# A change to a kernel

A Trainium2 kernel in raw Bass. Each change is traced through the code before it is run; then its result is given, and at the end why.

## The inputs

The reference program's inputs, by name, type and shape:

~~~text
x: float32 [16, 128, 256]
ctx_512: float32 [16, 128, 64]
L0_attn_conv_w: float32 [8192, 1, 4]
L0_attn_w_qkv: float32 [256, 8192]
L0_attn_w_z: float32 [256, 4096]
L0_attn_w_b: float32 [256, 32]
L0_attn_w_a: float32 [256, 32]
L0_attn_w_out: float32 [4096, 256]
L0_attn_dt_bias: float32 [32]
L0_attn_A_log: float32 [32]
L0_attn_norm_w: float32 [128]
L0_ffn_Wr: float32 [256, 7]
L0_ffn_br: float32 [7]
L0_ffn_gate_bias: float32 [7]
L0_ffn_Wup: float32 [7, 256, 256]
L0_ffn_bup: float32 [7, 256]
L0_ffn_Wgate: float32 [7, 256, 256]
L0_ffn_bgate: float32 [7, 256]
L0_ffn_Wdown: float32 [7, 256, 256]
L0_ffn_bdown: float32 [7, 256]
L0_ffn_Wsu: float32 [256, 256]
L0_ffn_bsu: float32 [256]
L0_ffn_Wsg: float32 [256, 256]
L0_ffn_bsg: float32 [256]
L0_ffn_Wsd: float32 [256, 256]
L0_ffn_bsd: float32 [256]
~~~

## The kernel

This version passes the check below. Parts that the changes do not touch are left out, as marked.

~~~python
import concourse.bass as bass
from concourse import mybir
from contextlib import ExitStack
B, S, H = 16, 128, 256
HV, HK = 32, 16
NSTEP = 4 * HK
LAG3, LAG4 = 8, 9
EARLY = 5
SLOTS = 9
RING = 12
NT = NSTEP + LAG4
NEG = -1.0e30
C_ONE, C_NW, C_M2, C_MQ, C_M1, C_PH, C_MH = 0, 1, 2, 3, 7, 9, 13
C_NK, C_R2, C_SK, C_NQ, C_SS, C_RR, C_XS = 24, 32, 144, 48, 96, 112, 128
C_DT, C_AL = 144, 176
W_KQ, W_V, W_Z = 0, 512, 1024
Q_BUP, Q_BGT, Q_WR, Q_BR, Q_GB, Q_W8, Q_MK = 0, 16, 32, 48, 56, 64, 72
Q_ST, Q_AG, Q_RS = 96, 192, 224
Q_MX, Q_RC, Q_XO = 256, 288, 320
Q_G, Q_BG, Q_F1, Q_F2, Q_T, Q_S, Q_P = 576, 608, 640, 672, 704, 736, 768
Q_ST2, Q_AG2, Q_RS2 = 832, 844, 848
XB, UB, SB = 4096, 16384, 17408
INV_OPS = 39
SEMS = """ld_x ld_small ld_kq ld_v ld_z ld_wo0 ld_wo1 ld_rows0 ld_rows1 ld_ctx ld_c st_rows st_out
st_x ld_xb st_t st_tn ld_tt ld_ta tn
cst idn xt_ps x_raw x_hi x_lo ba_ps ab pre sp gcum gt_ps
hi_kq lo_kq hi_v lo_v hi_z lo_z wo_scaled
kq_proj kq_tap3 kq_conv kq_silu sq norms nk r2 sk kq_mm kqs bp
dec dec_exp inv
ti_init zeros u1 u1_sb t64 t64_sb tt64 tt64_sb u2 u2_sb tt128 tt128_sb
z_mm z_silu v_proj v_tap3 v_conv v_silu v_tr vv d_mm delta o_mm og ss xs rr on on_tr on_T out_mm y_add
ln_s ln_a ln_v ln_pow x1 cc bias_tr bias_T ctx_rep x1_tr x1_T kb
score smax exp w_tr wt_act wt_dve pv att ln0 pow0 ln1 pow1
x2_tr x2_T gate_mm route route_exp p_tr p_T bias_mm y_bias
up u gate g_silu glu down y_exp""".split()
MIXED = ("s0 v5 s1 v6 ua0 v7 s2 s3 r2 ua1 s4 s5 ub0 s6 s7 ub1 r0 n ga0 ga1 r3 w0 w1 gb0 gb1 r1 w2 w3 r4 da0 w4 v0 "
# ... lines 37 to 58 left out
def decoder_layer(nc, x, ctx_kv, conv_w, w_qkv, w_z, w_b, w_a, w_out, dt_bias, a_log, norm_w,
# ... lines 60 to 63 left out
    ALU = mybir.AluOpType
    ACT = mybir.ActivationFunctionType
    AX = mybir.AxisListType
    st = ExitStack()
    with st:
        width = {}
        def sb(name, *dims):
            n = 1
            for d in dims:
                n *= d
            t = st.enter_context(nc.sbuf_tensor(name, [128, n], f32))
            width[name] = n
            return t
        def at(t, off, dims, p0=0, pn=128):
            w = width[t.name]
            return bass.AP(t, p0 * w + off, [[w, pn]] + [list(d) for d in dims])
        PS = [st.enter_context(nc.psum_tensor(f"ps{i}", [128, 512], f32)) for i in range(8)]
        for i in range(8):
            width[PS[i].name] = 512
        def ps(i, off=0, dims=((1, 512),), p0=0, pn=128):
            return at(PS[i], off, dims, p0, pn)
        sem = {k: st.enter_context(nc.semaphore("s_" + k)) for k in SEMS}
        sem_e = [st.enter_context(nc.semaphore(f"s_ld_e{e8}")) for e8 in range(8)]
        ld_rows = [sem["ld_rows0"], sem["ld_rows1"]]
        ld_wo = [sem["ld_wo0"], sem["ld_wo1"]]
        scratch = nc.dram_tensor("decay_rows", [HV, B, S], f32).ap()
        x_scr = nc.dram_tensor("x_blocks", [2, 4, 32, 32, 32], f32).ap()
        tt_scr = nc.dram_tensor("tt_blocks", [2, 4, 32, 32, 32], f32).ap()
        tn_scr = nc.dram_tensor("tn_blocks", [2, 4, 32, 32, 32], f32).ap()
        Y = sb("Y", B, H)
        BP = sb("BP", SLOTS, 8, 2, 128)
        TTF = sb("TTF", 8, 128)
        TA = sb("TA", 8, 64)
        U1 = sb("U1", 8, 32)
        U2 = sb("U2", 8, 64)
        WO = sb("WO", 2, 2, 256)
        EB = sb("EB", 2, 2, 4, 128)
        A1 = sb("A1", 2, 4, 128)
        A2 = sb("A2", 2, 4, 128)
        SQ = sb("SQ", 4, 2, 128)
        SZ = sb("SZ", 2, 4, 2, 128)
        DL = sb("DL", 8, 128)
        X = sb("X", 32, 32)
        TI = sb("TI", 32, 32)
        TM = sb("TM", 1024)
        UT = sb("UT", 256)
        HJ = sb("HJ", B, HV)
        CW = sb("CW", 64, 4)
        IDN = sb("IDN", 128)
        TRI = sb("TRI", 128)
        SM = sb("SM", 208)
        with ExitStack() as first:
            def sbr(name, n, dt=f32r):
                t = first.enter_context(nc.sbuf_tensor(name, [128, n], dt))
                width[name] = n
                return t
            XH, XL = sbr("XH", 4096), sbr("XL", 4096)
            WH, WL = sbr("WH", 1536), sbr("WL", 1536)
            WR = sbr("WR", 1536, f32)
            VV = sbr("VV", 1024, f32)
        KB = sb("KB", 32, 128)
        SC = sb("SC", 32, 128)
        WT = sb("WT", 32, 128)
        full = [[1, 1024]]
        idn = at(IDN, 0, [[1, 128]])
        one = at(SM, C_ONE, [[1, 1]])
        pr8 = range(8)
        def q(off, dims, p0=0, pn=128):
            return at(A1, off, dims, p0, pn)
        def kq_buf(n):
            return A2 if n < 6 and n % 2 else A1
        def z_half(m, i):
            return at(SZ, (m % 2) * 1024 + i * 512, [[1, 512]])
        def slot(n, off, dims, p0=0, pn=128):
            return at(BP, (n % SLOTS) * 2048 + off, dims, p0, pn)
        def y_row(b):
            return at(Y, b * 256, [[1, 256]])
        def x2_buf(g):
            return (A2, SZ)[g % 2]
        def u_buf(idx, off, dims):
            return at(BP, UB + off, dims) if idx % 2 == 0 else at(DL, off, dims)
        def s_buf(idx, off, dims):
            return at(SQ, off, dims) if idx % 2 == 0 else at(BP, SB + off, dims)
        def we(e8, part):
            return XB + e8 * 1536 + part * 512
        with nc.Block() as block:
            @block.sync
            def _(sp):
# ... lines 152 to 155 left out
                sp.dma_start(at(CW, 0, [[4, 64], [1, 4]]),
                             conv_w.rearrange("(t p) o k -> p t (o k)", p=128)).then_inc(sem["ld_small"], 16)
                sp.dma_start(at(SM, C_NW, [[1, 1]]), norm_w.rearrange("(p o) -> p o", o=1)).then_inc(sem["ld_small"], 16)
                sp.dma_start(at(SM, C_DT, [[1, 32]]),
                             dt_bias.rearrange("(o n) -> o n", o=1).broadcast_to([128, 32])).then_inc(sem["ld_small"], 16)
                sp.dma_start(at(SM, C_AL, [[1, 32]]),
                             a_log.rearrange("(o n) -> o n", o=1).broadcast_to([128, 32])).then_inc(sem["ld_small"], 16)
                def load_kq(hk):
                    if hk:
                        sp.wait_ge(sem["lo_kq"], hk)
                    for i, c in enumerate((HK * 128 + hk * 128, hk * 128)):
                        sp.dma_start(at(WR, W_KQ + i * 128, [[256, 2], [1, 128]]),
                                     w_qkv[:, c:c + 128].rearrange("(k p) n -> p k n", p=128)).then_inc(sem["ld_kq"], 16)
                def load_v(hk):
                    c = 2 * HK * 128 + 2 * hk * 128
                    if hk:
                        sp.wait_ge(sem["lo_v"], hk)
                    sp.dma_start(at(WR, W_V, [[256, 2], [1, 256]]),
                                 w_qkv[:, c:c + 256].rearrange("(k p) n -> p k n", p=128)).then_inc(sem["ld_v"], 16)
                def load_z(hk):
                    if hk:
                        sp.wait_ge(sem["lo_z"], hk)
                    else:
                        sp.wait_ge(sem["ba_ps"], 2)
                    sp.dma_start(at(WR, W_Z, [[256, 2], [1, 256]]),
                                 w_z[:, hk * 256:hk * 256 + 256].rearrange("(k p) n -> p k n", p=128)).then_inc(sem["ld_z"], 16)
                def load_wo(hk):
                    if hk >= 2:
                        sp.wait_ge(sem["out_mm"], 2 * (4 * (hk - 2) + 3) + 2)
                    sp.dma_start(at(WO, (hk % 2) * 512, [[256, 2], [1, 256]]),
                                 w_out[hk * 256:hk * 256 + 256, :].rearrange("(v p) n -> p v n", p=128)).then_inc(ld_wo[hk % 2], 16)
                def store_x(n):
                    j, g = divmod(n, 4)
                    sp.wait_ge(sem["bp"], 2 * n + 2)
                    if j >= 2:
                        sp.wait_ge(sem["ld_xb"], 16 * (j - 1))
                    for c in range(4):
                        sp.dma_start(x_scr[j % 2, c, 8 * g:8 * g + 8].rearrange("i s t -> s i t"),
                                     slot(n, 32 * c, [[256, 8], [1, 32]], 32 * c, 32)).then_inc(sem["st_x"], 16)
                def load_x(j):
                    sp.wait_ge(sem["st_x"], 256 * (j + 1))
                    if j:
                        sp.wait_ge(sem["inv"], INV_OPS * j)
                    sp.dma_start(at(X, 0, full), x_scr[j % 2].rearrange("c i s t -> (c i) (s t)")).then_inc(sem["ld_xb"], 16)
                def store_t(j):
                    sp.wait_ge(sem["inv"], INV_OPS * (j + 1))
                    if j >= 2:
                        sp.wait_ge(sem["ld_tt"], 256 * (j - 1))
                    sp.dma_start(tt_scr[j % 2].rearrange("c i s t -> (c i) (s t)"), at(TI, 0, full)).then_inc(sem["st_t"], 16)
                    sp.wait_ge(sem["tn"], j + 1)
                    if j >= 2:
                        sp.wait_ge(sem["ld_ta"], 192 * (j - 1))
                    sp.dma_start(tn_scr[j % 2].rearrange("c i s t -> (c i) (s t)"), at(TM, 0, full)).then_inc(sem["st_tn"], 16)
                def load_ta(m):
                    j, g = divmod(m, 4)
                    if g == 0:
                        sp.wait_ge(sem["st_tn"], 16 * (j + 1))
                    if m:
                        sp.wait_ge(sem["u2"], m)
                    for c, off in enumerate((0, 32, 0)):
                        sp.dma_start(at(TA, off, [[64, 8], [1, 32]], 32 * c, 32),
                                     tn_scr[j % 2, c, 8 * g:8 * g + 8].rearrange("i s t -> s i t")).then_inc(sem["ld_ta"], 16)
                def load_tt(m):
                    j, g = divmod(m, 4)
                    if g == 0:
                        sp.wait_ge(sem["st_t"], 16 * (j + 1))
                    if m:
                        sp.wait_ge(sem["d_mm"], 2 * m)
                    else:
                        sp.wait_ge(sem["zeros"], 1)
                    for c in range(4):
                        sp.dma_start(at(TTF, 32 * c, [[128, 8], [1, 32]], 32 * c, 32),
                                     tt_scr[j % 2, c, 8 * g:8 * g + 8].rearrange("i s t -> s i t")).then_inc(sem["ld_tt"], 16)
                def load_rows(n):
                    hk, g = divmod(n, 4)
                    if n >= 2:
                        sp.wait_ge(sem["bp"], 2 * (n - 2) + 2)
                    for v in range(2):
                        h = 2 * hk + v
                        sp.dma_start(at(EB, (n % 2) * 1024 + v * 512, [[1, 512]]),
                                     scratch[h:h + 1, 4 * g:4 * g + 4, :].rearrange("o b t -> o (b t)").broadcast_to([128, 512])
                                     ).then_inc(ld_rows[n % 2], 16)
# ... lines 238 to 277 left out
                        sp.wait_ge(sem["kq_mm"], 2 * NSTEP)
                        sp.wait_ge(sem["bp"], 2 * NSTEP)
# ... lines 280 to 302 left out
            def _(pool):
                cst = sem["cst"]
                def select(ap, pattern, base, cm, fill, op, then):
                    pool.wait_ge(cst, then - 1)
                    pool.affine_select(out=ap, in_=ap, compare_op=op, fill=fill, base=base, pattern=pattern,
                                       channel_multiplier=cm).then_inc(cst, 1)
                def split_lo(name, off, j):
                    pool.wait_ge(sem["hi_" + name], j + 1)
                    pool.tensor_tensor(at(WL, off, [[1, 512]]), at(WR, off, [[1, 512]]), at(WH, off, [[1, 512]]).bitcast(f32),
                                       ALU.subtract).then_inc(sem["lo_" + name], 1)
                def scale_wo(hk):
                    w = at(WO, (hk % 2) * 512, [[1, 512]])
                    pool.wait_ge(ld_wo[hk % 2], 16 * (hk // 2 + 1))
                    if hk == 0:
                        pool.wait_ge(sem["ld_small"], 96)
                    pool.tensor_scalar(w, w, at(SM, C_NW, [[1, 1]]), 1.0, ALU.mult, ALU.mult).then_inc(sem["wo_scaled"], 1)
                def decay(n):
                    hk, g = divmod(n, 4)
# ... lines 321 to 325 left out
                    pool.tensor_tensor(ap3, ap3, at(HJ, 4 * g * 32 + 2 * hk, [[1, 2], [32, 4], [0, 128]]),
                                       ALU.add).then_inc(sem["dec"], 1)
                    ap2 = at(EB, o, [[128, 8], [1, 128]])
                    pool.wait_ge(sem["dec"], 2 * n + 1)
                    pool.affine_select(out=ap2, in_=ap2, compare_op=ALU.is_ge, fill=NEG, base=0, pattern=[[0, 8], [1, 128]],
                                       channel_multiplier=-1).then_inc(sem["dec"], 1)
                def block_keys(b):
                    for hf in range(2):
                        pool.wait_ge(sem["x1_T"], 2 * b + 2)
                        if b:
                            pool.wait_ge(sem["score"], 8 * b)
                        else:
                            pool.wait_ge(sem["d_mm"], 2 * NSTEP)
                            pool.wait_ge(sem["cc"], 3)
                        pool.tensor_tensor(at(KB, hf * 2048, [[128, 16], [1, 128]]),
                                           at(X, 512 + (b % 2) * 256 + hf * 128, [[0, 16], [1, 128]]),
                                           q(Q_MK, [[1, 16], [0, 128]]), ALU.mult).then_inc(sem["kb"], 1)
                pool.memset(idn, 0.0).then_inc(cst, 1)
                select(idn, [[-1, 128]], 0, 1, 1.0, ALU.not_equal, 2)
                pool.memset(at(TRI, 0, [[1, 128]]), 1.0).then_inc(cst, 1)
                select(at(TRI, 0, [[1, 128]]), [[1, 128]], 0, -1, 0.0, ALU.is_ge, 4)
                pool.memset(one, 1.0).then_inc(cst, 1)
                pool.memset(at(SM, C_M2, [[1, 1]]), 1.0).then_inc(cst, 1)
                select(at(SM, C_M2, [[1, 1]]), [[0, 1]], -64, 1, 0.0, ALU.is_ge, 7)
                pool.memset(at(SM, C_PH, [[1, 4]]), 0.5).then_inc(cst, 1)
                pool.memset(at(SM, C_MH, [[1, 8]]), -0.5).then_inc(cst, 1)
                pool.wait_ge(cst, 9)
                split_lo("kq", W_KQ, 0)
                split_lo("v", W_V, 0)
                scale_wo(0)
                for n in range(NT):
# ... lines 357 to 359 left out
                    if n % 4 == 3 and n + 1 < NSTEP:
                        split_lo("kq", W_KQ, n // 4 + 1)
                    if s1:
                        buf = kq_buf(n)
                        pool.wait_ge(sem["kq_silu"], n + 1)
                        if n:
                            pool.wait_ge(sem["bp"], 2 * n)
                        pool.tensor_tensor(at(SQ, 0, full), at(buf, 0, full), at(buf, 0, full), ALU.mult).then_inc(sem["sq"], 1)
                        pool.wait_ge(sem["nk"], 2 * n + 1)
                        if n >= 8:
                            pool.wait_ge(sem["vv"], 4 * (n - 8) + 4)
                        pool.tensor_tensor(at(SM, C_SK + (n % 8) * 4, [[1, 4]]), at(SM, C_NK, [[1, 4]]),
                                           at(SM, C_PH, [[1, 4]]), ALU.pow).then_inc(sem["sk"], 1)
                    if sv and vn % 4 == 3 and vn + 1 < NSTEP:
                        split_lo("v", W_V, vn // 4 + 1)
# ... lines 375 to 385 left out
                    if s3:
                        xs, rr, szp = at(SM, C_XS, [[1, 8]]), at(SM, C_RR, [[1, 8]]), at(SZ, (m % 2) * 1024, [[128, 8], [1, 128]])
                        xs2 = at(SM, C_XS, [[2, 4], [1, 2]])
                        pool.wait_ge(sem["ss"], m + 1)
                        pool.tensor_scalar(xs, at(SM, C_SS, [[1, 8]]), 1.0 / 128, 1.0, ALU.mult, ALU.mult).then_inc(sem["xs"], 1)
                        pool.wait_ge(sem["xs"], 2 * m + 1)
                        pool.wait_ge(sem["nk"], 2 * m + 2)
                        pool.tensor_tensor(xs2, xs2, at(SM, C_NQ + (m % RING) * 4, [[1, 4], [0, 2]]), ALU.add).then_inc(sem["xs"], 1)
                        pool.wait_ge(sem["xs"], 2 * m + 2)
                        pool.tensor_tensor(rr, xs, at(SM, C_MH, [[1, 8]]), ALU.pow).then_inc(sem["rr"], 1)
                        pool.wait_ge(sem["rr"], m + 1)
                        pool.tensor_tensor(szp, szp, at(SM, C_RR, [[1, 8], [0, 128]]), ALU.mult).then_inc(sem["on"], 1)
                    if NSTEP - 4 <= k < NSTEP:
                        g = k % 4
# ... lines 400 to 402 left out
                    if m == NSTEP - 2:
                        mk = q(Q_MK, [[1, 16]])
                        pool.wait_ge(sem["bp"], 2 * NSTEP)
                        pool.memset(at(EB, 8, [[9, 128]]), 1.0)
                        pool.wait_ge(sem["kq_mm"], 2 * NSTEP)
                        pool.memset(mk, 1.0).then_inc(sem["cc"], 1)
                        pool.wait_ge(sem["cc"], 1)
# ... lines 410 to 421 left out
                for kind, a, i in mixed_steps():
# ... lines 423 to 428 left out
                    elif kind == "f":
                        for b in range(4 * a, 4 * a + 4):
                            rs = q(Q_RS2 + 50 + b % 4, [[1, 1]])
                            pool.wait_ge(sem["ln1"], 4 * b + 3)
                            pool.tensor_tensor(rs, rs, at(SM, C_MH, [[1, 1]]), ALU.pow).then_inc(sem["pow1"], 1)
            @block.scalar
            def _(act):
                def split_hi(name, off, j):
                    act.wait_ge(sem["ld_" + name], (32 if name == "kq" else 16) * (j + 1))
                    if j and name == "kq":
                        act.wait_ge(sem["kq_proj"], 8 * j)
                    if j and name == "v":
                        act.wait_ge(sem["v_proj"], 8 * j)
                    if j and name == "z":
                        act.wait_ge(sem["z_mm"], 8 * j)
                    act.activation(at(WH, off, [[1, 512]]), at(WR, off, [[1, 512]]), ACT.Copy).then_inc(sem["hi_" + name], 1)
                def kq_tap3(n):
                    back = n - 2 if n < 6 else n - 1
                    if back >= 0:
                        act.wait_ge(sem["kq_mm"], 2 * back + 2)
                    if n == 0:
                        act.wait_ge(sem["ld_small"], 96)
                    for i, tile in enumerate((HK + n // 4, n // 4)):
                        act.wait_ge(sem["kq_proj"], 2 * n + 1 + i)
                        act.activation(at(kq_buf(n), i * 512, [[1, 512]]), ps(i), ACT.Copy,
                                       scale=at(CW, tile * 4 + 3, [[1, 1]])).then_inc(sem["kq_tap3"], 1)
                def decay_exp(n):
                    act.wait_ge(sem["dec"], 2 * n + 2)
                    act.activation(at(EB, (n % 2) * 1024, full), at(EB, (n % 2) * 1024, full), ACT.Exp).then_inc(sem["dec_exp"], 1)
                def x1_T(b):
                    act.wait_ge(sem["x1_tr"], b + 1)
                    if b >= 2:
                        act.wait_ge(sem["score"], 8 * (b - 1))
                    if b == 0:
                        act.wait_ge(sem["inv"], INV_OPS * HK)
                    act.activation(at(X, (b % 2) * 256, [[1, 256]]), ps(4, 0, [[1, 256]]), ACT.Copy,
                                   scale=8.0 ** -0.5).then_inc(sem["x1_T"], 1)
                    if b >= 2:
                        act.wait_ge(sem["kb"], 2 * (b - 1))
                    act.activation(at(X, 512 + (b % 2) * 256, [[1, 256]]), ps(4, 256, [[1, 256]]), ACT.Copy).then_inc(sem["x1_T"], 1)
# ... lines 469 to 494 left out
                        act.wait_ge(sem["kq_conv"], 6 * n + 6)
                        act.activation(at(kq_buf(n), 0, full), at(kq_buf(n), 0, full), ACT.Silu).then_inc(sem["kq_silu"], 1)
# ... lines 497 to 501 left out
                                       ACT.Copy).then_inc(sem["t64_sb"], 1)
# ... lines 503 to 517 left out
                        act.wait_ge(sem["r2"], n + 1)
                        for b in range(4):
                            act.wait_ge(sem["kq_mm"], 2 * n + 1 + b // 2)
                            act.activation(at(SQ, b * 256, [[1, 256]]), ps(2 + b // 2, (b % 2) * 256, [[1, 256]]), ACT.Copy,
                                           scale=at(SM, C_R2 + b, [[1, 1]])).then_inc(sem["kqs"], 1)
# ... lines 523 to 548 left out
                        act.wait_ge(sem["sk"], vn + 1)
# ... lines 550 to 616 left out
            def _(dve):
                def tap(name, n, buf, tiles, s):
                    for i, tile in enumerate(tiles):
                        acc = at(buf, i * 512 + s, [[128, 4], [1, 128 - s]])
                        if s == 1:
                            dve.wait_ge(sem[name + "_tap3"], 2 * n + 1 + i)
                        else:
                            dve.wait_ge(sem[name + "_conv"], 6 * n + 2 * (s - 2) + i + 1)
                        dve.scalar_tensor_tensor(acc, ps(i, 0, [[128, 4], [1, 128 - s]]), at(CW, tile * 4 + 3 - s, [[1, 1]]), acc,
                                                 ALU.mult, ALU.add).then_inc(sem[name + "_conv"], 1)
                def kq_tap(n, s):
                    tap("kq", n, kq_buf(n), (HK + n // 4, n // 4), s)
                def v_tap(n, s):
                    tap("v", n, A2, (32 + 2 * (n // 4), 33 + 2 * (n // 4)), s)
# ... lines 631 to 700 left out
                def pump(count):
                    while count and under_way:
                        said = next(under_way[0], "over")
                        if said == "over":
                            under_way.pop(0)
                        else:
                            count -= 1
# ... lines 708 to 710 left out
                        dve.wait_ge(sem["kq_mm"], 2 * NSTEP)
# ... lines 712 to 721 left out
                def apply_x1(g):
                    dve.wait_ge(sem["ln_pow"], g + 1)
                    for b in range(4 * g, 4 * g + 4):
                        dve.tensor_scalar(y_row(b), y_row(b), q(Q_AG + 2 * b, [[1, 1]]), q(Q_RS + b, [[1, 1]]),
                                          ALU.subtract, ALU.mult).then_inc(sem["x1"], 1)
                def norm_rows(b, stats, aggr, rs, ln, power):
                    dve.bn_stats(q(stats, [[1, 6]]), y_row(b)).then_inc(ln, 1)
                    dve.wait_ge(ln, 4 * b + 1)
                    dve.bn_aggr(q(aggr, [[1, 2]]), q(stats, [[1, 6]])).then_inc(ln, 1)
                    dve.wait_ge(ln, 4 * b + 2)
                    dve.tensor_scalar(q(rs, [[1, 1]]), q(aggr + 1, [[1, 1]]), 1e-5, None, ALU.add).then_inc(ln, 1)
                    dve.wait_ge(power, b + 1)
                    dve.tensor_scalar(y_row(b), y_row(b), q(aggr, [[1, 1]]), q(rs, [[1, 1]]), ALU.subtract,
                                      ALU.mult).then_inc(ln, 1)
# ... lines 736 to 748 left out
                for half in range(2):
                    dve.wait_ge(sem["ba_ps"], half + 1)
                    dve.tensor_scalar(at(SZ, half * 512, [[64, 8], [1, 32]]), ps(half, 0, [[64, 8], [1, 32]]), -1.0, None,
                                      ALU.mult).then_inc(sem["ab"], 1)
                    dve.tensor_tensor(at(SZ, half * 512 + 32, [[64, 8], [1, 32]]), ps(half, 32, [[64, 8], [1, 32]]),
                                      at(SM, C_DT, [[0, 8], [1, 32]]), ALU.add).then_inc(sem["ab"], 1)
                pre, spl = sem["pre"], sem["sp"]
                tm, az, lnx, tiny = at(TM, 0, full), at(SZ, 1024, full), at(X, 0, full), at(DL, 0, full)
                dve.wait_ge(pre, 2)
                dve.tensor_scalar(tm, az, 1.0, None, ALU.add).then_inc(spl, 1)
                dve.wait_ge(pre, 4)
                dve.tensor_scalar(tm, tm, -1.0, None, ALU.add).then_inc(spl, 1)
                dve.wait_ge(spl, 2)
                dve.tensor_scalar(tiny, tm, 0.0, None, ALU.is_equal).then_inc(spl, 1)
                dve.wait_ge(spl, 3)
                dve.tensor_tensor(tm, tm, tiny, ALU.add).then_inc(spl, 1)
                dve.tensor_tensor(lnx, lnx, tiny, ALU.add).then_inc(spl, 1)
                dve.wait_ge(spl, 4)
                dve.reciprocal(tm, tm).then_inc(spl, 1)
                dve.wait_ge(spl, 5)
                dve.tensor_tensor(az, az, lnx, ALU.mult).then_inc(spl, 1)
                dve.wait_ge(spl, 7)
                dve.tensor_tensor(az, az, tm, ALU.mult).then_inc(spl, 1)
                dve.wait_ge(spl, 8)
                dve.scalar_tensor_tensor(at(SZ, 0, full), at(SZ, 0, full), 0.0, az, ALU.max, ALU.add).then_inc(spl, 1)
                dve.wait_ge(spl, 9)
                dve.scalar_tensor_tensor(at(TM, 0, [[32, 16], [1, 32]]), at(SZ, 32, [[64, 16], [1, 32]]), -1.0,
                                         at(SM, C_AL, [[0, 16], [1, 32]]), ALU.mult, ALU.mult).then_inc(spl, 1)
                dve.wait_ge(sem["gcum"], 1)
                dve.tensor_copy(at(TM, 512, [[1, 512]]), ps(2)).then_inc(spl, 1)
                dve.wait_ge(spl, 11)
                dve.scalar_tensor_tensor(at(HJ, 0, [[32, 16], [1, 32]]), at(TM, 512, [[32, 16], [1, 32]]), -1.0,
                                         at(SZ, 0, [[64, 16], [1, 32]]), ALU.mult, ALU.subtract).then_inc(spl, 1)
                dve.wait_ge(sem["gt_ps"], 1)
                dve.tensor_copy(at(X, 0, [[1, 512]]), ps(3)).then_inc(spl, 1)
                kq_tap(0, 1)
                for n in range(NT):
# ... lines 786 to 792 left out
                    if s3:
                        dve.wait_ge(sem["u1"], m + 1)
                        for i in range(2):
                            dve.tensor_scalar(at(U1, 0, [[1, 256]], 32 + 64 * i, 32), ps(6 + i, 0, [[1, 256]], 32 + 64 * i, 32),
                                              -1.0, None, ALU.mult).then_inc(sem["u1_sb"], 1)
                    if s1:
                        if n > EARLY or n == 0:
                            kq_tap(n, 3)
                            pump(rate)
                        if n < EARLY:
                            for s in (1, 2, 3):
                                kq_tap(n + 1, s)
                                pump(rate)
                    pump(3 * rate)
                    if s3:
                        dve.wait_ge(sem["tt64"], m + 1)
                        for i in range(2):
                            dve.tensor_copy(at(TTF, 32 + 64 * i, [[128, 8], [1, 32]], 64 * i, 32),
                                            ps(6 + i, 0, [[32, 8], [1, 32]], 64 * i, 32)).then_inc(sem["tt64_sb"], 1)
                    if n % 4 == 3:
                        pump(1000)
# ... lines 814 to 816 left out
                    if s3:
                        if k > NSTEP - 4:
                            apply_x1(k % 4 - 1)
                    if sv:
                        v_tap(vn, 1)
                        pump(rate)
                    if s1:
                        dve.wait_ge(sem["norms"], n + 1)
                        if n:
                            dve.wait_ge(sem["sk"], n)
                        dve.tensor_scalar(at(SM, C_NK, [[1, 4]]), ps(6, 0, [[1, 4]]), 1e-6, None, ALU.add).then_inc(sem["nk"], 1)
                        dve.tensor_scalar(at(SM, C_NQ + (n % RING) * 4, [[1, 4]]), ps(6, 4, [[1, 4]]), 1e-6, 128e-6, ALU.add,
                                          ALU.mult).then_inc(sem["nk"], 1)
                        dve.wait_ge(sem["nk"], 2 * n + 1)
                        if n:
                            dve.wait_ge(sem["kqs"], 4 * n)
                        dve.reciprocal(at(SM, C_R2, [[1, 4]]), at(SM, C_NK, [[1, 4]])).then_inc(sem["r2"], 1)
                    if sv:
                        v_tap(vn, 2)
                        pump(rate)
                    pump(rate)
                    if s3:
                        dve.wait_ge(sem["tt128"], m + 1)
                        dve.tensor_copy(at(TTF, 64, [[128, 8], [1, 64]], 0, 64),
                                        ps(6, 0, [[64, 8], [1, 64]], 0, 64)).then_inc(sem["tt128_sb"], 1)
                    if sv:
                        v_tap(vn, 3)
                        pump(rate)
                    if s1:
                        dve.wait_ge(sem["kqs"], 4 * n + 4)
                        dve.wait_ge(sem["dec_exp"], n + 1)
                        if n >= SLOTS:
                            dve.wait_ge(sem["o_mm"], 2 * (n - SLOTS) + 2)
                        for v in range(2):
                            dve.tensor_tensor(slot(n, v * 256, [[512, 4], [128, 2], [1, 128]]),
                                              at(SQ, 0, [[256, 4], [128, 2], [1, 128]]),
                                              at(EB, (n % 2) * 1024 + v * 512, [[128, 4], [0, 2], [1, 128]]),
                                              ALU.mult).then_inc(sem["bp"], 1)
                    if k == NSTEP - 1:
                        apply_x1(2)
                    if s4:
                        for i in range(2):
                            yo = at(Y, (4 * (k % 4) + 2 * i) * 256, [[1, 512]])
                            dve.wait_ge(sem["out_mm"], 2 * k + 1 + i)
                            if k >= 4:
                                dve.wait_ge(sem["y_add"], 2 * (k - 4) + 1 + i)
                            dve.tensor_tensor(yo, yo, ps(7 - i), ALU.add).then_inc(sem["y_add"], 1)
                            pump(2 * rate)
                    if s3:
                        dve.wait_ge(sem["z_silu"], 2 * m + 2)
                        for i in range(2):
                            dve.wait_ge(sem["o_mm"], 2 * m + 1 + i)
                            dve.tensor_tensor(z_half(m, i), z_half(m, i), ps(6 + i), ALU.mult).then_inc(sem["og"], 1)
                    if EARLY <= n and n + 1 < NSTEP:
                        kq_tap(n + 1, 1)
# ... lines 872 to 881 left out
                def r(off):
                    return q(off, [[8, 4], [1, 7]])
                def rb(off):
                    return q(off, [[1, 4], [0, 7]])
                def top(f, c):
# ... lines 887 to 890 left out
                    dve.wait_ge(rt, c + 2)
                    dve.tensor_tensor(r(Q_T), r(Q_T), q(Q_W8, [[0, 4], [1, 7]]), ALU.mult).then_inc(rt, 1)
                    dve.wait_ge(rt, c + 3)
                    dve.tensor_reduce(q(Q_S, [[1, 4]]), r(Q_T), AX.X, ALU.max).then_inc(rt, 1)
# ... lines 895 to 898 left out
                for kind, a, i in mixed_steps():
# ... lines 900 to 941 left out
                    elif kind == "r2":
# ... lines 943 to 947 left out
                        dve.wait_ge(rt, c + 2)
                        dve.tensor_tensor(r(Q_P + 32 * (a % 2)), r(Q_T), rb(Q_S), ALU.mult).then_inc(rt, 1)
                    elif kind == "r4":
                        for j in range(2):
                            yo = at(Y, (4 * a + 2 * j) * 256, [[1, 512]])
                            dve.wait_ge(sem["bias_mm"], 2 * a + j + 1)
                            dve.wait_ge(sem["x2_T"], 2 * a + 2)
                            dve.tensor_tensor(yo, yo, ps(2 + j), ALU.add).then_inc(sem["y_bias"], 1)
                    elif kind == "g":
                        s_ap = s_buf(a, i * 512, [[1, 512]])
                        dve.wait_ge(sem["g_silu"], 2 * a + i + 1)
                        dve.tensor_tensor(s_ap, s_ap, u_buf(a, i * 512, [[1, 512]]), ALU.mult).then_inc(sem["glu"], 1)
                    elif kind == "d":
                        g, e8 = divmod(a, 8)
# ... lines 962 to 965 left out
                        for b in range(2):
# ... lines 967 to 969 left out
                            dve.scalar_tensor_tensor(yo, ps(i, b * 256, [[1, 256]]),
                                                     q(Q_P + 32 * (g % 2) + 8 * (2 * i + b) + e8, [[1, 1]]), yo, ALU.mult,
                                                     ALU.add).then_inc(sem["y_exp"], 1)
                    elif kind == "f":
                        for b in range(4 * a, 4 * a + 4):
# ... lines 975 to 977 left out
            def _(pe):
                def three(out, sa, sb_, ma, mb, kt):
                    pe.matmul(out, sa, ma, start=(kt == 0), stop=False)
                    pe.matmul(out, sa, mb, start=False, stop=False)
                    return pe.matmul(out, sb_, ma, start=False, stop=(kt == 1))
                def proj(bank, off, g):
                    for kt in range(2):
                        w, xo = off + kt * 256, kt * 2048 + g * 512
                        t = three(ps(bank), at(WH, w, [[1, 128]]), at(WL, w, [[1, 128]]), at(XH, xo, [[1, 512]]),
                                  at(XL, xo, [[1, 512]]), kt)
                    return t
                def kq_proj(n):
                    if n >= NSTEP:
                        return
                    if n % 4 == 0:
                        pe.wait_ge(sem["lo_kq"], n // 4 + 1)
                    vn = n - 1 - LAG3 + 1
                    for i in range(2):
                        if vn >= 0:
                            pe.wait_ge(sem["v_conv"], 6 * vn + 5 + i)
                        elif n:
                            pe.wait_ge(sem["kq_conv"], 6 * (n - 1) + 5 + i)
                        else:
                            pe.wait_ge(sem["ab"], 2 * i + 2)
                            pe.wait_ge(sem["x_lo"], 8)
                        proj(i, W_KQ + 128 * i, n % 4).then_inc(sem["kq_proj"], 1)
                def x1_tr(b):
                    pe.wait_ge(sem["x1"], b + 1)
                    if b >= 2:
                        pe.wait_ge(sem["att"], 3 * (b - 2) + 2)
                    elif b:
                        pe.wait_ge(sem["on_T"], 2 * NSTEP - 1)
                    else:
                        pe.wait_ge(sem["delta"], 2 * NSTEP - 1)
                    for kt in range(2):
                        pe.transpose(ps(4, kt * 128, [[1, 128]]), at(Y, b * 256 + kt * 128, [[1, 128]]), idn)
                    if b == 0:
                        pe.wait_ge(sem["ctx_rep"], 4)
                    for hf in range(2):
                        t = pe.transpose(ps(4, 256 + hf * 128, [[1, 128]]), at(BP, b * 256 + hf * 128, [[1, 128]]), idn)
                    t.then_inc(sem["x1_tr"], 1)
# ... lines 1019 to 1035 left out
                pe.wait_ge(sem["cst"], 9)
                pe.matmul(ps(2), at(TRI, 0, [[1, 128]]), at(TM, 0, [[1, 512]]), start=True, stop=True).then_inc(sem["gcum"], 1)
                pe.wait_ge(sem["sp"], 11)
                for c in range(4):
# ... lines 1040 to 1042 left out
                for n in range(NT):
# ... lines 1044 to 1046 left out
                    if s3:
                        hk, g = divmod(m, 4)
                        pe.wait_ge(sem["ld_ta"], 48 * (m + 1))
                        for i in range(2):
                            if m:
                                pe.wait_ge(sem["og"], 2 * m - 1 + i)
                            else:
                                pe.wait_ge(sem["nk"], 2 * (n - 1) + 2)
                            r0 = 64 * i
                            for pr in pr8:
                                t = pe.matmul(ps(6 + i, pr * 32, [[1, 32]], r0 + 32, 32), slot(m, pr * 256 + r0 + 32, [[1, 32]], r0, 32),
                                              at(TA, pr * 64, [[1, 32]], r0, 32), start=True, stop=True)
                        t.then_inc(sem["u1"], 1)
                        if g == 0:
# ... lines 1061 to 1063 left out
                            for b in range(2):
                                for kt in range(2):
                                    xo, w = kt * 2048 + (4 * g + 2 * i + b) * 128, W_Z + kt * 256
                                    t = three(ps(4 + i, b * 256, [[1, 256]]), at(XH, xo, [[1, 128]]), at(XL, xo, [[1, 128]]),
                                              at(WH, w, [[1, 256]]), at(WL, w, [[1, 256]]), kt)
                            t.then_inc(sem["z_mm"], 1)
                    if n < EARLY:
                        kq_proj(n + 1)
                    if s3:
                        pe.wait_ge(sem["ld_tt"], 64 * (m + 1))
                        pe.wait_ge(sem["u1_sb"], 2 * m + 2)
                        for pr in pr8:
                            t = pe.matmul(ps(6, 256 + pr * 32, [[1, 32]], 32, 32), at(TTF, pr * 128 + 32, [[1, 32]], 32, 32),
                                          at(U1, pr * 32, [[1, 32]], 32, 32), start=True, stop=True)
                        t.then_inc(sem["t64"], 1)
                        for i in range(2):
                            r0 = 32 + 64 * i
                            for pr in pr8:
                                t = pe.matmul(ps(6 + i, pr * 32, [[1, 32]], 64 * i, 32), at(U1, pr * 32, [[1, 32]], r0, 32),
                                              at(TTF, pr * 128 + r0, [[1, 32]], r0, 32), start=True, stop=True)
                        t.then_inc(sem["tt64"], 1)
                    if sv:
                        if vn % 4 == 0:
                            pe.wait_ge(sem["lo_v"], vn // 4 + 1)
                        for i in range(2):
                            if s1:
                                pe.wait_ge(sem["kq_conv"], 6 * n + 5 + i)
                            else:
                                pe.wait_ge(sem["v_conv"], 6 * (vn - 1) + 5 + i)
                            proj(i, W_V + 128 * i, vn % 4).then_inc(sem["v_proj"], 1)
                    if s3:
                        pe.wait_ge(sem["t64_sb"], m + 1)
                        pe.wait_ge(sem["tt64_sb"], 2 * m + 2)
                        for pr in pr8:
                            t = pe.matmul(ps(7, pr * 64, [[1, 64]], 64, 64), slot(m, pr * 256 + 64, [[1, 64]], 0, 64),
                                          at(TA, pr * 64, [[1, 64]], 0, 64), start=True, stop=True)
                        t.then_inc(sem["u2"], 1)
                    if s1:
                        buf = kq_buf(n)
                        pe.wait_ge(sem["sq"], n + 1)
                        if s3:
                            pe.wait_ge(sem["t64_sb"], m + 1)
                            pe.wait_ge(sem["tt64_sb"], 2 * m + 2)
                        elif n:
                            pe.wait_ge(sem["nk"], 2 * n)
                        for i in range(2):
                            for b in range(4):
                                t = pe.matmul(ps(6, i * 4 + b, [[1, 1]]), at(SQ, i * 512 + b * 128, [[1, 128]]), one, start=True, stop=True)
                        t.then_inc(sem["norms"], 1)
                        for b in range(4):
                            if n and b % 2 == 0:
                                pe.wait_ge(sem["kqs"], 4 * (n - 1) + 2 + b)
                            t = pe.matmul(ps(2 + b // 2, (b % 2) * 256, [[1, 256]]), at(buf, b * 128, [[1, 128]]),
                                          at(buf, b * 128, [[512, 2], [1, 128]]), start=True, stop=True)
                            if b % 2:
                                t.then_inc(sem["kq_mm"], 1)
                    if s3:
                        pe.wait_ge(sem["u2_sb"], m + 1)
                        if s1:
                            pe.wait_ge(sem["nk"], 2 * n + 2)
                        for pr in pr8:
                            t = pe.matmul(ps(6, pr * 64, [[1, 64]], 0, 64), at(U2, pr * 64, [[1, 64]], 64, 64),
                                          at(TTF, pr * 128 + 64, [[1, 64]], 64, 64), start=True, stop=True)
                        t.then_inc(sem["tt128"], 1)
                    if s4:
                        pe.wait_ge(sem["on"], k + 1)
# ... lines 1130 to 1192 left out
                        pe.wait_ge(sem["kqs"], 4 * NSTEP)
# ... lines 1194 to 1198 left out
                        2: (sem["kqs"], 4 * NSTEP - 2), 3: (sem["bias_T"], 1)}
# ... lines 1200 to 1304 left out
_INS = ['x', 'ctx_512', 'L0_attn_conv_w', 'L0_attn_w_qkv', 'L0_attn_w_z', 'L0_attn_w_b', 'L0_attn_w_a',
# ... lines 1306 to 1308 left out
def kernel(**inputs):
# ... lines 1310 to 1315 left out
    for name in _INS:
        a = _np.ascontiguousarray(inputs[name])
        arrays[f"in_{name}_dram"] = a
        args.append(nc.dram_tensor(f"in_{name}_dram", a.shape, _mybir.dt.from_np(a.dtype), kind="ExternalInput").ap())
    args.append(nc.dram_tensor("out_0_dram", (16, 128, 256), _mybir.dt.float32, kind="ExternalOutput").ap())
# ... lines 1321 to 1324 left out
~~~

## The check

Each version is built for the chip and then run in the instruction-level simulator with its race detector on. The run must end, and the outputs must be finite and agree with the reference within bounds. A version can fail by a data race, a semaphore race, a deadlock, NaN or inf, wrong values, a read of memory that it has not written, or a refusal by the build. The simulator fills memory that was never written with NaN and refuses most reads of bytes that still belong to an earlier tile.

## Change 1, to the kernel above

~~~diff
--- before.py
+++ after.py
@@ -11,7 +11,7 @@
 NT = NSTEP + LAG4
 NEG = -1.0e30
 C_ONE, C_NW, C_M2, C_MQ, C_M1, C_PH, C_MH = 0, 1, 2, 3, 7, 9, 13
-C_NK, C_R2, C_SK, C_NQ, C_SS, C_RR, C_XS = 24, 32, 144, 48, 96, 112, 128
+C_DG, C_NK, C_R2, C_SK, C_NQ, C_SS, C_RR, C_XS = 184, 24, 32, 144, 48, 96, 112, 128
 C_DT, C_AL = 144, 176
 W_KQ, W_V, W_Z = 0, 512, 1024
 Q_BUP, Q_BGT, Q_WR, Q_BR, Q_GB, Q_W8, Q_MK = 0, 16, 32, 48, 56, 64, 72
@@ -25,7 +25,7 @@
 st_x ld_xb st_t st_tn ld_tt ld_ta tn
 cst idn xt_ps x_raw x_hi x_lo ba_ps ab pre sp gcum gt_ps
 hi_kq lo_kq hi_v lo_v hi_z lo_z wo_scaled
-kq_proj kq_tap3 kq_conv kq_silu sq norms nk r2 sk kq_mm kqs bp
+kq_proj kq_tap3 kq_conv kq_silu sq nq_mm nq dg nk r2 sk kq_mm kqs bp
 dec dec_exp inv
 ti_init zeros u1 u1_sb t64 t64_sb tt64 tt64_sb u2 u2_sb tt128 tt128_sb
 z_mm z_silu v_proj v_tap3 v_conv v_silu v_tr vv d_mm delta o_mm og ss xs rr on on_tr on_T out_mm y_add
@@ -101,6 +101,7 @@
         A1 = sb("A1", 2, 4, 128)
         A2 = sb("A2", 2, 4, 128)
         SQ = sb("SQ", 4, 2, 128)
+        Q2 = sb("Q2", 4, 128)
         SZ = sb("SZ", 2, 4, 2, 128)
         DL = sb("DL", 8, 128)
         X = sb("X", 32, 32)
@@ -363,9 +364,10 @@
                         buf = kq_buf(n)
                         pool.wait_ge(sem["kq_silu"], n + 1)
                         if n:
-                            pool.wait_ge(sem["bp"], 2 * n)
-                        pool.tensor_tensor(at(SQ, 0, full), at(buf, 0, full), at(buf, 0, full), ALU.mult).then_inc(sem["sq"], 1)
-                        pool.wait_ge(sem["nk"], 2 * n + 1)
+                            pool.wait_ge(sem["nq_mm"], n)
+                        qh = at(buf, 512, [[1, 512]])
+                        pool.tensor_tensor(at(Q2, 0, [[1, 512]]), qh, qh, ALU.mult).then_inc(sem["sq"], 1)
+                        pool.wait_ge(sem["nk"], n + 1)
                         if n >= 8:
                             pool.wait_ge(sem["vv"], 4 * (n - 8) + 4)
                         pool.tensor_tensor(at(SM, C_SK + (n % 8) * 4, [[1, 4]]), at(SM, C_NK, [[1, 4]]),
@@ -389,7 +391,7 @@
                         pool.wait_ge(sem["ss"], m + 1)
                         pool.tensor_scalar(xs, at(SM, C_SS, [[1, 8]]), 1.0 / 128, 1.0, ALU.mult, ALU.mult).then_inc(sem["xs"], 1)
                         pool.wait_ge(sem["xs"], 2 * m + 1)
-                        pool.wait_ge(sem["nk"], 2 * m + 2)
+                        pool.wait_ge(sem["nq"], m + 1)
                         pool.tensor_tensor(xs2, xs2, at(SM, C_NQ + (m % RING) * 4, [[1, 4], [0, 2]]), ALU.add).then_inc(sem["xs"], 1)
                         pool.wait_ge(sem["xs"], 2 * m + 2)
                         pool.tensor_tensor(rr, xs, at(SM, C_MH, [[1, 8]]), ALU.pow).then_inc(sem["rr"], 1)
@@ -803,6 +805,10 @@
                             for s in (1, 2, 3):
                                 kq_tap(n + 1, s)
                                 pump(rate)
+                    if 1 <= n <= NSTEP:
+                        dve.wait_ge(sem["nq_mm"], n)
+                        dve.tensor_scalar(at(SM, C_NQ + ((n - 1) % RING) * 4, [[1, 4]]), ps(7, 256, [[1, 4]]), 1e-6, 128e-6, ALU.add,
+                                          ALU.mult).then_inc(sem["nq"], 1)
                     pump(3 * rate)
                     if s3:
                         dve.wait_ge(sem["tt64"], m + 1)
@@ -820,21 +826,24 @@
                     if sv:
                         v_tap(vn, 1)
                         pump(rate)
-                    if s1:
-                        dve.wait_ge(sem["norms"], n + 1)
-                        if n:
-                            dve.wait_ge(sem["sk"], n)
-                        dve.tensor_scalar(at(SM, C_NK, [[1, 4]]), ps(6, 0, [[1, 4]]), 1e-6, None, ALU.add).then_inc(sem["nk"], 1)
-                        dve.tensor_scalar(at(SM, C_NQ + (n % RING) * 4, [[1, 4]]), ps(6, 4, [[1, 4]]), 1e-6, 128e-6, ALU.add,
-                                          ALU.mult).then_inc(sem["nk"], 1)
-                        dve.wait_ge(sem["nk"], 2 * n + 1)
-                        if n:
-                            dve.wait_ge(sem["kqs"], 4 * n)
-                        dve.reciprocal(at(SM, C_R2, [[1, 4]]), at(SM, C_NK, [[1, 4]])).then_inc(sem["r2"], 1)
                     if sv:
                         v_tap(vn, 2)
                         pump(rate)
                     pump(rate)
+                    if s1:
+                        for b in range(4):
+                            if b % 2 == 0:
+                                dve.wait_ge(sem["kq_mm"], 2 * n + 1 + b // 2)
+                            dve.scalar_tensor_tensor(at(SQ, b * 256, [[1, 128]]), ps(2 + b // 2, (b % 2) * 256, [[1, 128]]), 1.0, idn,
+                                                     ALU.mult, ALU.mult, accum_out=at(SM, C_DG + b, [[1, 1]])).then_inc(sem["dg"], 1)
+                        dve.wait_ge(sem["dg"], 4 * n + 4)
+                        if n:
+                            dve.wait_ge(sem["sk"], n)
+                        dve.tensor_scalar(at(SM, C_NK, [[1, 4]]), at(SM, C_DG, [[1, 4]]), 1e-6, None, ALU.add).then_inc(sem["nk"], 1)
+                        dve.wait_ge(sem["nk"], n + 1)
+                        if n:
+                            dve.wait_ge(sem["kqs"], 4 * n)
+                        dve.reciprocal(at(SM, C_R2, [[1, 4]]), at(SM, C_NK, [[1, 4]])).then_inc(sem["r2"], 1)
                     if s3:
                         dve.wait_ge(sem["tt128"], m + 1)
                         dve.tensor_copy(at(TTF, 64, [[128, 8], [1, 64]], 0, 64),
@@ -1001,6 +1010,11 @@
                             pe.wait_ge(sem["ab"], 2 * i + 2)
                             pe.wait_ge(sem["x_lo"], 8)
                         proj(i, W_KQ + 128 * i, n % 4).then_inc(sem["kq_proj"], 1)
+                def q_norms(n):
+                    pe.wait_ge(sem["sq"], n + 1)
+                    for b in range(4):
+                        t = pe.matmul(ps(7, 256 + b, [[1, 1]]), at(Q2, b * 128, [[1, 128]]), one, start=True, stop=True)
+                    t.then_inc(sem["nq_mm"], 1)
                 def x1_tr(b):
                     pe.wait_ge(sem["x1"], b + 1)
                     if b >= 2:
@@ -1051,7 +1065,7 @@
                             if m:
                                 pe.wait_ge(sem["og"], 2 * m - 1 + i)
                             else:
-                                pe.wait_ge(sem["nk"], 2 * (n - 1) + 2)
+                                pe.wait_ge(sem["nq"], n - 1)
                             r0 = 64 * i
                             for pr in pr8:
                                 t = pe.matmul(ps(6 + i, pr * 32, [[1, 32]], r0 + 32, 32), slot(m, pr * 256 + r0 + 32, [[1, 32]], r0, 32),
@@ -1067,6 +1081,12 @@
                                     t = three(ps(4 + i, b * 256, [[1, 256]]), at(XH, xo, [[1, 128]]), at(XL, xo, [[1, 128]]),
                                               at(WH, w, [[1, 256]]), at(WL, w, [[1, 256]]), kt)
                             t.then_inc(sem["z_mm"], 1)
+                            if i == 0 and n <= NSTEP:
+                                pe.wait_ge(sem["u1_sb"], 2 * m + 2)
+                                q_norms(n - 1)
+                    elif 1 <= n:
+                        pe.wait_ge(sem["nq"], n - 1)
+                        q_norms(n - 1)
                     if n < EARLY:
                         kq_proj(n + 1)
                     if s3:
@@ -1076,6 +1096,8 @@
                             t = pe.matmul(ps(6, 256 + pr * 32, [[1, 32]], 32, 32), at(TTF, pr * 128 + 32, [[1, 32]], 32, 32),
                                           at(U1, pr * 32, [[1, 32]], 32, 32), start=True, stop=True)
                         t.then_inc(sem["t64"], 1)
+                        if n <= NSTEP:
+                            pe.wait_ge(sem["nq"], n)
                         for i in range(2):
                             r0 = 32 + 64 * i
                             for pr in pr8:
@@ -1100,16 +1122,7 @@
                         t.then_inc(sem["u2"], 1)
                     if s1:
                         buf = kq_buf(n)
-                        pe.wait_ge(sem["sq"], n + 1)
-                        if s3:
-                            pe.wait_ge(sem["t64_sb"], m + 1)
-                            pe.wait_ge(sem["tt64_sb"], 2 * m + 2)
-                        elif n:
-                            pe.wait_ge(sem["nk"], 2 * n)
-                        for i in range(2):
-                            for b in range(4):
-                                t = pe.matmul(ps(6, i * 4 + b, [[1, 1]]), at(SQ, i * 512 + b * 128, [[1, 128]]), one, start=True, stop=True)
-                        t.then_inc(sem["norms"], 1)
+                        pe.wait_ge(sem["kq_silu"], n + 1)
                         for b in range(4):
                             if n and b % 2 == 0:
                                 pe.wait_ge(sem["kqs"], 4 * (n - 1) + 2 + b)
@@ -1119,8 +1132,6 @@
                                 t.then_inc(sem["kq_mm"], 1)
                     if s3:
                         pe.wait_ge(sem["u2_sb"], m + 1)
-                        if s1:
-                            pe.wait_ge(sem["nk"], 2 * n + 2)
                         for pr in pr8:
                             t = pe.matmul(ps(6, pr * 64, [[1, 64]], 0, 64), at(U2, pr * 64, [[1, 64]], 64, 64),
                                           at(TTF, pr * 128 + 64, [[1, 64]], 64, 64), start=True, stop=True)
~~~

### Trace

1. Hunks in order.
   - Constants: `C_DG` = 184, in SM (208 wide).
   - SEMS: `norms` goes; `nq_mm nq dg` come.
   - New buffer Q2, 512 floats.
   - Pool: squares only the q half into Q2; waits `nq_mm` n instead of `bp`; `nk` now counts n+1; the xs step waits `nq` m+1.
   - DVE: reads `ps(7, 256, [[1, 4]])` into C_NQ for 1 ≤ n ≤ NSTEP.
   - DVE: the k norm moves after v_tap 2 and is the diagonal of banks 2 and 3, with junk to SQ and sums to C_DG.
   - PE: new `q_norms` on bank 7 columns 256–259.
   - PE: the u1 wait for m = 0 becomes `nq` n-1.
   - PE: `q_norms(n - 1)` is called inside the z loop of `s3`, or in `elif 1 <= n:`.
   - PE: a `nq` n wait before tt64.
   - PE: the norms block goes and `kq_silu` is waited on instead.
   - PE: the `nk` wait before tt128 goes.

2. C_DG occupies 184–187, inside C_AL's 176–207. The last printed read of C_AL is the DVE `scalar_tensor_tensor` that brings `spl` to 10. DVE then waits `spl` 11 before the loop, so that read ends before the first C_DG write. Any mixed-phase use of SM in hidden lines is not judged.

3. Is the diagonal the right quantity? `kq_mm` multiplies stationary `buf[b*128]` (k, since i = 0 is tile `HK + n // 4`) by k and then q. Columns 0–127 of each 256 are k·kᵀ, and times `idn` with a sum this gives |k|² per partition. in0 is PSUM, in1 and out are SBUF: one PSUM tensor input, which the Trainium skill's PSUM page permits. IDN was made under `cst`, before PE's `cst` 9 wait, which `gcum` passes to DVE.

4. SQ. DVE writes junk to columns b·256..+127 in trip n. The previous bp(n-1) read of SQ is an earlier DVE instruction, and before the junk DVE waits for a count raised by an instruction that it issued after that read (`kq_conv`, in trip 5 `inv`). ACT's kqs(n) waits `r2` n+1, which follows `wait_ge(sem["dg"], 4 * n + 4)` and `nk` n+1, so the junk lands before ACT overwrites it. kqs(n) ended before bp(n), by `kqs` 4n+4. Closed.

5. Banks 2 and 3. DVE waits `kq_mm` 2n+1 for bank 2 and 2n+2 for bank 3. PE's next write to bank 2 waits `kqs` 4n+2, which follows r2(n), which follows all four reads. No overlap on either bank.

6. Bank 7, early trips. n = 1: PE waits `nq` 0, then q_norms(0) waits `sq` 1; DVE waits `nq_mm` 1, reads and makes `nq` 1. n = 2: PE waits `nq` 1 before writing. At n = 8 (m = 0) u1 waits `nq` 7, made in DVE trip 7. Each write follows the previous read.

7. Bank 7, middle trip n = 20, m = 12. u1 writes banks 6 and 7, and DVE reads them into U1, raising `u1_sb` to 26. PE waits `u1_sb` 2·12+2 = 26 before q_norms(19). t64 touches bank 6 only; tt64 touches 7 and waits `nq` 20, after DVE's read. Bank 7 is clean here, and the cross-waits progress: DVE makes u1_sb before it waits `nq_mm` 20.

8. The removed waits. Formerly `kq_mm(n)` followed `sq(n)`, so `kq_tap3(n+1)` waiting on `kq_mm` also covered Pool's read of the buffer. Now PE waits only `kq_silu`. For n+1 ≤ 6 the printed `q_norms(n - 1)` on PE comes before kq_proj(n+1), which covers the buffer being reused. For n+1 = 7, A1 is reused from n = 6; tap3(7) waits `kq_mm` 14 and `kq_proj`, neither of which implies `sq` 7. Whether ACT's `decay_exp(6)`, behind Pool's decay(6), restores the order depends on the placement of those calls in left-out lines. This stays a possible race.

9. Counts of the renamed semaphores. `nk` now rises once per trip: Pool waits n+1 and DVE n+1, which agree. `nq` m+1 in Pool's xs: m = n - 8, so `nq` reaches m+1 many trips before. `sq` rises once for each s1 trip, 64 in all. `nq` rises for n = 1..64, also 64 in all.

10. Last trips. NT = 64 + 9 = 73, so n runs to 72. At n = 64, m = 56, `s3` holds and `n <= NSTEP` lets q_norms(63) run: `sq` 64 is reached. For n = 65..71 `s3` still holds with m up to 63, and both guards `n <= NSTEP` skip the new work.

11. What does n = 72 do? m = n - LAG3 = 64. The lag is supported by `vn = n - 1 - LAG3 + 1` in kq_proj, which is the previous trip's vn. Must `s3` be false there? If it held, PE would wait `ld_ta` 48·65 = 3120, while 64 loads of 48 give 3072. DVE agrees: under `s3` it runs `apply_x1(k % 4 - 1)` for k = 61 and 62, and k = 63 has its own line `if k == NSTEP - 1: apply_x1(2)`, outside `s3`.

12. So at n = 72 PE falls to
   `elif 1 <= n:`
   `pe.wait_ge(sem["nq"], n - 1)`.
   It has no upper bound. The indentation pairs it with `if s3:`, as the z loop sits one level deeper. The wait asks `nq` ≥ 71. The only increment of `nq` is DVE's, under `if 1 <= n <= NSTEP:`, and its total is 64. The value never comes.

13. Could it slip past? Even past that line, q_norms(71) waits `sq` 72 while Pool makes 64. PE is therefore stuck before out_mm of k = 63 (`s4` at n = 72). DVE in trip 72 waits `out_mm` 2·63+1 = 127 for y_add and stops too, and the mixed phase behind PE never begins. This holds for every schedule.

14. Weighing. The hang at trip 72 follows from printed constants and waits, and is certain. The A1 overwrite of step 8 is only possible, since hidden call order may close it; if it were flagged, it would come earlier in the run. The bank, SQ and C_DG accesses close. The forecast is a deadlock on PE's `nq` wait in the last trip.

Verdict before the run: it deadlocks (chance of passing: 3 in 100).

### Result

The version deadlocked.

~~~text
DeadlockException: Deadlock detected!
simulate(): machine quiescent with 6 timeline(s) still parked — deadlock:
  Core 0: PE is stuck at I-28352 (EventSemaphore, just before kernel.py:1016): s_nq (Sem145) is 64 and must be >= 71. Everything found on this core that adds to it has run; DVE I-14112 (TensorScalarPtr, kernel.py:810) is the last in program order.
  Core 0: DVE is stuck at I-14481 (EventSemaphore, just before kernel.py:872): s_out_mm (Sem186) is 126 and must be >= 127. PE I-28373 (Matmult, kernel.py:1163) would add 1, but comes 18 instructions after I-28352, where PE is stuck; 1 more instruction would add to it.
  Core 0: ACT is stuck at I-7691 (EventSemaphore, just before kernel.py:536): s_on_tr (Sem184) is 126 and must be >= 127. PE I-28362 (Matmult, kernel.py:1149) would add 1, but comes 9 instructions after I-28352, where PE is stuck; 1 more instruction would add to it.
  Core 0: SP is stuck at I-1569 (DMACopy, kernel.py:301): s_ln1 (Sem210) is 0 and must be >= 4. DVE I-15129 (BNStats, kernel.py:730) would add 1, but comes 387 instructions after I-14481, where DVE is stuck; 63 more instructions would add to it.
  Core 0: PL is stuck at I-3116 (TensorTensor, kernel.py:403): s_ln_v (Sem190) is 3 and must be >= 4. DVE I-14497 (TensorScalarPtr, kernel.py:722) would add 1, but comes 12 instructions after I-14481, where DVE is stuck.
~~~

## Trying a fix

Step 12 found this: PE's stop, `s_nq` at 64 needing 71, is the wait `nq` n - 1 in trip 72. The DVE stop, `s_out_mm` 126 below 127, follows from it as step 13 says. The new `elif` needs the upper bound that the other new guards carry.

~~~diff
--- before.py
+++ after.py
@@ -1085,5 +1085,5 @@
                                 pe.wait_ge(sem["u1_sb"], 2 * m + 2)
                                 q_norms(n - 1)
-                    elif 1 <= n:
+                    elif 1 <= n <= NSTEP:
                         pe.wait_ge(sem["nq"], n - 1)
                         q_norms(n - 1)
~~~

The branch now serves trips 1 to 7 alone, and trip 64 still calls `q_norms(63)` under `s3`, so `sq`, `nq_mm` and `nq` all end at 64. Trip 72 goes straight on to `out_mm`. The possible A1 race of step 8 is left alone, since the run passed those trips without a report. The mixed phase, unreached so far, carries the remaining risk, though DVE enters it with `nq_mm` 64 already seen. Chance of passing: 82 in 100.

The patched version passed the check.

The run confirms that the bound cures the fault: PE leaves trip 72, and the mixed phase, not reached before, runs to its end within bounds; the patched version was not run on a chip. The patch gives up nothing of the change, as no q norm is left to make after trip 64. The order doubted in step 8 still rests on left-out lines; a `sq` wait in `kq_tap3` would state it.

## Why change 1 failed

A wait for at least a count can end only if the increments in the whole program reach that count; here the wait asks for 71, and the code makes 64 increments of `nq`. Before the change, the norm matmuls and the `sq` wait before them stood under `s1`, so no drain trip reached them. Pool's `nk` wait under `s3` did run in drain trips, but it asked for at most 128, which is the total that `nk` reached. A chip would hang too (not run): the Trainium skill's page on debugging hangs names unsatisfiable semaphore waits as a cause.

The trace in hindsight. The forecast was right, and steps 10 to 13 decided it. Step 11 inferred that `s3` is false at n = 72 although its definition is left out; the message settles that, since PE stopped at the wait in the `elif` arm. Step 2 left the use of SM in hidden lines unjudged.

Step 8's doubt, whether `kq_tap3(7)` can overwrite A1 before Pool has read it for `sq` 7, rested on hidden call order. The patched version keeps those lines, and its run raised no race; on a chip this stays not run.

To carry over. When work is moved to a later trip in a pipelined loop, run the drain trips by hand: compare the highest value that each new or moved wait asks for with the total number of increments.
